# A change to a kernel

A Trainium2 kernel in raw Bass. Each change is traced through the code before it is run; then its result is given, and at the end why.

## The inputs

From the reference program:

~~~python
kernel_name = 'mk_cond_resid_d4_seqx_r4_8e9143'
~~~

The reference program's inputs, by name, type and shape:

~~~text
x: float32 [16, 256, 256]
itok_B_0_7: int32 [16]
condB_zX: float32 [16]
condB_zY: float32 [16]
condB_zR: float32 [16]
fside_BxSxS_0: float32 [16, 256, 256]
itok_B_18_1004: int32 [16]
itok_B_0_2: int32 [16]
L0_cond_weight: float32 [8, 256, 256]
L0_cond_bias: float32 [8, 256]
L2_cond_Wq: float32 [256, 256]
L2_cond_bq: float32 [256]
L2_cond_Wk: float32 [256, 256]
L2_cond_bk: float32 [256]
L2_cond_Wv: float32 [256, 256]
L2_cond_bv: float32 [256]
L2_cond_Wo: float32 [256, 256]
L2_cond_bo: float32 [256]
L2_cond_b_prev: float32 [1, 1, 256]
L2_cond_b_self: float32 [1, 1, 256]
L3_cond_wi: float32 [5, 256, 1024]
L3_cond_wo: float32 [5, 1024, 256]
L3_cond_swi: float32 [2, 256, 1024]
L3_cond_swo: float32 [2, 1024, 256]
L3_cond_g1: float32 [768, 256]
L3_cond_g2: float32 [256, 3]
~~~

## The kernel

This version passes the check below. Parts that the changes do not touch are left out, as marked.

~~~python
from contextlib import ExitStack
import numpy as np
import concourse.bass as bass
from concourse import mybir
ALU = mybir.AluOpType
ACT = mybir.ActivationFunctionType
F32 = mybir.dt.float32
F32R = mybir.dt.float32r
BF16 = mybir.dt.bfloat16
F16 = mybir.dt.float16
I32 = mybir.dt.int32
AX_X = mybir.AxisListType.X
P = 128
B = 16
S = 256
D = 256
C = D // P
H = 16
DH = D // H
SCALE = 1.0 / DH ** 0.5
HALF = H // 2
F = 1024
FC = F // P
NE = 3
CHOSEN = 2
STEPS = 4
LSTEPS = NE * STEPS
VW = 3 * DH + 1
ROWS_MAX = 3 * DH + 1
# ... lines 30 to 54 stand in the diff
def in_turn(i, names=BODY):
    for name in names:
# ... lines 57 to 67 stand in the diff
        return
    eng.wait_ge(sem, value)
def build(nc, x, side, seq_len, subject, label, z, w0, b0, wqkvo, vecs, wi, wo, swi, swo,
          g1, g2, consts, iota, out):
    with ExitStack() as ctx:
        def sb(name, shape, dt=F32):
            return ctx.enter_context(nc.sbuf_tensor(name, shape, dt))
        def bank(name):
            return ctx.enter_context(nc.psum_tensor(name, [P, 512], F32))
        def sem(name):
            return ctx.enter_context(nc.semaphore(name))
        exp_hi = sb("exp_hi", [P, NE, 2 * C * F], F32R)
        exp_lo = sb("exp_lo", [P, NE, 2 * C * F], F32R)
# ... lines 81 to 83 left out
        gate1 = sb("gate1", [P, NE * C, D])
        gate2 = sb("gate2", [P, C, 3])
        ident = sb("ident", [P, P])
        head_ones = sb("head_ones", [P, C * H])
        lap_mats = sb("lap_mats", [P, 4 * P], F32R)
        vec = sb("vec", [P, C, NVEC])
        ebias = sb("ebias", [P, 3, C])
# ... lines 91 to 95 left out
        x_nat = sb("x_nat", [P, C, D])
        s_nat = sb("s_nat", [P, C, D])
        w0_nat = sb("w0_nat", [P, C, D])
# ... lines 99 to 109 stand in the diff
        s_lo = sb("s_lo", [P, C, S], F32R)
        p_hi = sb("p_hi", [P, C, S], F32R)
# ... lines 112 to 119 stand in the diff
        x3_lo = sb("x3_lo", [P, C, S], F32R)
        q_rows = sb("q_rows", [P, HALF, S], F32R)
        k_rows = sb("k_rows", [P, HALF, S], F32R)
        v_self = sb("v_self", [P, C, D])
        v_cols = sb("v_cols", [P, C, H, VW], BF16)
        s_self = sb("s_self", [P, C, H])
        s_max = sb("s_max", [P, C, H])
        d_self = sb("d_self", [P, C, H])
        p_self = sb("p_self", [P, C, H])
        max_rows = sb("max_rows", [H, 2, S], F32R)
        mask_rows = max_rows[:, 0, :]
        prob = sb("prob", [P, NPROB, 2 * S])
        prob_hi = sb("prob_hi", [P, NPROB, 2 * S], F16)
        prob_lo = sb("prob_lo", [P, NPROB, 2 * S], F16)
        den = sb("den", [P, C, H])
        hid_hi = sb("hid_hi", [P, 2, 2 * S], F32R)
# ... lines 136 to 142 stand in the diff
        pv_bank = [bank("pv0"), bank("pv1")]
        hid_bank = [bank("hid0"), bank("hid1")]
        out_bank = [bank("out0"), bank("out1")]
# ... lines 146 to 155 left out
        small_in = sem("small_in")
        raw_in = sem("raw_in")
        filled = sem("filled")
# ... lines 159 to 165 stand in the diff
        k_placed = sem("k_placed")
        mask_placed = sem("mask_placed")
        max_placed = sem("max_placed")
# ... lines 169 to 176 left out
        pv_done = sem("pv_done")
# ... lines 178 to 183 left out
        wo_done = sem("wo_done")
# ... lines 185 to 191 left out
        e_out_done = sem("e_out_done")
        gate_done = sem("gate_done")
        gate_relu = sem("gate_relu")
# ... lines 195 to 200 stand in the diff
        early_link = sem("early_link")
        attention_link = sem("attention_link")
        wo_link = sem("wo_link")
        rest_link = sem("rest_link")
        def front_psum(name):
            return front_bank[USE[name] % 2]
        def chunked(t):
            return t[:, :].rearrange("p (c t) -> p c t", c=C)
        def wait_filled(eng, i, name):
            wait(eng, filled, NU, i, USE[name] + 1)
        def wait_freed_dve(eng, i, name):
            wait(eng, freed_dve, len(DVE_ORDER), i, DVE_ORDER.index(name) + 1)
# ... lines 213 to 219 stand in the diff
        def expert_w(part, e):
            w_in = part[:, e, 0:C * F].rearrange("p (k f) -> p k f", k=C)
# ... lines 222 to 225 left out
        def _(sp):
# ... lines 227 to 234 left out
            def load_small(b, who):
                sp.dma_start(b0_sb[:, :], b0[bass.ds(who, 1)].rearrange("o p c -> (o p) c")).then_inc(small_in, 16)
                sp.dma_start(z_sb[:, :], z[bass.ds(b, 1)].to_broadcast([P, 3])).then_inc(small_in, 16)
# ... lines 238 to 240 left out
            def load_wo(kind):
                sp.dma_start(raw[:, :].rearrange("p (f d) -> p f d", d=D),
                             wo[bass.ds(kind, 1)].rearrange("o (f p) d -> p (o f) d", p=P)).then_inc(raw_in, 16)
# ... lines 244 to 250 left out
            def place(rows, part, first_row, done):
                for e in range(2):
                    sp.dma_start(rows[64 * e + first_row:64 * e + first_row + DH, :, :].bitcast(F32),
                                 part[64 * e:64 * e + 64, :, :].bitcast(F32)).then_inc(done, 16)
            def stage(name, i):
                first = isinstance(i, int) and i == 0
                if name == "xT":
                    nxt = (i + 1) % B
                    wait_filled(sp, i, "xT")
# ... lines 260 to 263 left out
                elif name == "wT":
                    who = chooser(subject_sb, (i + 1) % B, w0.shape[0])
                    wait_filled(sp, i, "wT")
                    load_w0(who)
                elif name == "sT":
                    wait_filled(sp, i, "sT")
# ... lines 270 to 273 left out
                elif name == "q":
                    wait(sp, hi_done, NHI, i, HI_OF["q"])
                    place(q_rows, p_hi, 0, q_placed)
                    place(q_rows, p_hi, 2 * DH, q_placed)
                elif name == "lap":
                    wait_freed_dve(sp, i, "q")
                    place(q_rows, p_lo, DH, q_placed)
# ... lines 281 to 283 left out
                    if first:
                        sp.wait_ge(w_split, 2)
# ... lines 286 to 295 stand in the diff
                elif name == "mT":
                    wait_freed_dve(sp, i, "mT")
# ... lines 298 to 305 left out
                elif name == "wo_load":
                    kind = chooser(label_sb, i, wo.shape[0])
                    wait(sp, w_split, PARTS, i, 5)
                    load_wo(kind)
                elif name == "out1":
# ... lines 311 to 323 left out
            sp.dma_start(vec[:, :, :], vecs).then_inc(consts_in, 16)
            sp.dma_start(e_out[:, 0, :, :].rearrange("p c t -> p (c t)"), consts[:, P:5 * P]).then_inc(consts_in, 16)
            sp.dma_start(head_ones[:, :], consts[:, 5 * P:5 * P + C * H]).then_inc(consts_in, 16)
            sp.dma_start(iota_sb[:, :], iota).then_inc(consts_in, 16)
            sp.dma_start(len_sb[:, :], seq_len).then_inc(consts_in, 16)
            sp.dma_start(gate1[:, :, :], g1.rearrange("(k p) f -> p k f", p=P)).then_inc(consts_in, 16)
            sp.dma_start(gate2[:, :, :], g2.rearrange("(k p) f -> p k f", p=P)).then_inc(consts_in, 16)
# ... lines 331 to 349 left out
            sp.wait_ge(small_in, 32 * (B + 1))
            sp.wait_ge(stored, 16 * (B + 1))
        @block.tensor
        def _(pe):
# ... lines 354 to 357 left out
            def linear(n):
                return (lin_hi[:, n, :].rearrange("p (k f) -> p k f", k=C),
                        lin_lo[:, n, :].rearrange("p (k f) -> p k f", k=C))
            def feature_major(psum, w, a_hi, a_lo):
                for c in range(C):
                    for k in range(C):
                        last = product(psum[:, c * S:(c + 1) * S], w[0][:, k, c * P:(c + 1) * P],
                                       w[1][:, k, c * P:(c + 1) * P], a_hi[:, k, :], a_lo[:, k, :], k == 0, k == C - 1)
                return last
# ... lines 367 to 378 left out
            def open_bank(i, name):
                u, seq = USE[name] - 2, i
                if u < 0:
                    u, seq = u + NU, i - 1
                (wait_freed_act if USES[u] in ACT_FREES else wait_freed_dve)(pe, seq, USES[u])
                return front_bank[USE[name] % 2]
            def attend(i, h):
# ... lines 386 to 397 left out
                last.then_inc(pv_done, 1)
            def front(name, i):
# ... lines 400 to 413 left out
                elif name == "x1":
                    wait_freed_dve(pe, i, "wT")
                    last = feature_major(psum, (p_hi, p_lo), x_hi, x_lo)
                elif name == "ks":
                    wait_freed_dve(pe, i, "sT")
                    last = feature_major(psum, linear(1), s_hi, s_lo)
                elif name == "q":
                    last = feature_major(psum, linear(0), s_hi, s_lo)
                elif name == "lap":
# ... lines 423 to 429 left out
                        nc.tensor.matmul(acc, across, x_hi[:, 1 - c, :], start=False, stop=False)
                        last = nc.tensor.matmul(acc, across, x_lo[:, 1 - c, :], start=False, stop=True)
# ... lines 432 to 438 stand in the diff
                                                    head_ones[:, c * H:(c + 1) * H], start=(c == 0), stop=(c == C - 1))
                elif name == "kp":
                    wait(pe, x2_split, 1, i, 1)
                    last = feature_major(psum, linear(1), x_hi, x_lo)
                elif name == "vp":
                    last = token_major(psum, linear(2), x_hi, x_lo)
                elif name[0] == "S":
                    h = int(name[1:])
                    if h == 0:
                        wait(pe, q_placed, 16 * 6, i, 16 * 6)
                        wait(pe, k_placed, 16 * 6, i, 16 * 6)
                        wait(pe, mask_placed, 16, i, 16)
                    at, slot = 64 * (h // HALF), h % HALF
                    for t in range(C):
                        last = nc.tensor.matmul(psum[:, t * S:(t + 1) * S], q_rows[at:at + ROWS_MAX, slot, t * P:(t + 1) * P],
                                                k_rows[at:at + ROWS_MAX, slot, :], start=True, stop=True)
                elif name == "mT":
                    wait(pe, max_done, 1, i, 1)
                    for t in range(C):
                        last = nc.tensor.transpose(psum[0:H, t * P:(t + 1) * P], s_max[:, t, :], ident[:, :])
# ... lines 459 to 487 left out
            def project(s, j):
# ... lines 489 to 491 left out
                if s and s % STEPS == 0:
                    wait(pe, e_out_done, NE, j, e)
                for f in range(2):
                    n = 2 * (s % STEPS) + f
                    if e == CHOSEN and f == 0:
                        wait(pe, w_split, PARTS, j, 6 + s % STEPS)
                    for c in range(C):
                        last = product(out_bank[c][:, 0:S], hi[:, n, c * P:(c + 1) * P], lo[:, n, c * P:(c + 1) * P],
# ... lines 500 to 502 left out
            def rest(name, j):
                if name == "aT":
                    wait(pe, att_done, 1, j, 1)
# ... lines 506 to 528 stand in the diff
                    t = int(name[3])
                    if t == 0:
                        wait(pe, mixed, 1, j, 1)
                    wait(pe, hid_split, LSTEPS, j, LSTEPS - 1 + t)
                    for c in range(C):
                        last = nc.tensor.transpose(hid_bank[t][:, c * P:(c + 1) * P],
                                                   e_out[:, CHOSEN, c, t * P:(t + 1) * P], ident[:, :])
# ... lines 536 to 538 left out
            for c in range(C):
                for k in range(C):
                    at = k * D + c * P
                    nc.tensor.matmul(pv_bank[0][:, c:c + 1], raw[:, at:at + P], vec[:, k, B_SELF:B_SELF + 1],
                                     start=(k == 0), stop=(k == C - 1))
            for c in range(C):
                for k in range(C):
                    at = C * D + k * D + c * P
                    last = nc.tensor.matmul(pv_bank[0][:, 2 + 2 * c:4 + 2 * c], raw[:, at:at + P],
                                            vec[:, k, B_PREV:B_PREV + 2], start=(k == 0), stop=(k == C - 1))
# ... lines 549 to 556 left out
            for i in range(FIRST):
                for name, seq in in_turn(i):
                    stage(name, seq)
            with pe.Fori(FIRST, LAST) as i:
                for name, seq in in_turn(i):
                    stage(name, seq)
            for i in range(LAST, B + 2):
                for name, seq in in_turn(i):
                    stage(name, seq)
        @block.scalar
        def _(act):
            def round_hi(i, name, dst, bias=None):
                wait_filled(act, i, name)
                psum = chunked(front_psum(name))
                if bias is None:
                    last = nc.scalar.activation(dst[:, :, :], psum, ACT.Copy)
                else:
                    for c in range(C):
                        last = nc.scalar.activation(dst[:, c, :], psum[:, c, :], ACT.Identity, bias=bias[:, c:c + 1])
# ... lines 576 to 589 stand in the diff
                    for c in range(C):
                        last = nc.scalar.activation(ksT[:, c, :], psum[:, c, :], ACT.Identity, bias=ebias[:, 1, c:c + 1])
                    last.then_inc(freed_act, 1)
# ... lines 593 to 600 stand in the diff
                elif name == "vp":
                    wait_filled(act, i, name)
                    psum = chunked(front_psum(name))
                    for t in range(C):
                        last = nc.scalar.activation(v_cols[:, t, :, 0:DH], psum[:, t, :].rearrange("p (h d) -> p h d", d=DH), ACT.Copy)
                    last.then_inc(v_hi, 1)
                elif name == "mT":
                    wait(act, d_self_done, 1, i, 1)
                    nc.scalar.activation(p_self[:, :, :], d_self[:, :, :], ACT.Exp, scale=SCALE).then_inc(p_self_done, 1)
                elif name[0] == "E":
                    h = int(name[1:])
                    wait_filled(act, i, name)
# ... lines 613 to 622 stand in the diff
                nc.scalar.activation(exp_hi[:, CHOSEN, first:last], raw[:, at:at + last - first], ACT.Copy).then_inc(chosen_hi, 1)
            def keep_output(e, j):
                wait(act, step_done, LSTEPS, j, (e + 1) * STEPS)
                for c in range(C):
                    last = nc.scalar.activation(e_out[:, e, c, :], out_bank[c][:, 0:S], ACT.Copy)
                last.then_inc(e_out_done, 1)
# ... lines 629 to 637 stand in the diff
                elif name[:-1] == "wo_part":
                    n, size = int(name[-1]), C * F // STEPS
                    chosen_hi_part(C * F + n * size, C * F + (n + 1) * size, 2, j)
                elif name[0] == "H":
# ... lines 642 to 645 left out
                    nc.scalar.activation(hid_hi[:, s % 2, :], hid_bank[s % 2][:, :], ACT.Relu).then_inc(hid_hi_done, 1)
                elif name[0] == "P" and int(name[1:]) % STEPS == STEPS - 1:
                    keep_output(int(name[1:]) // STEPS, j)
# ... lines 649 to 654 stand in the diff
                    if t == 0:
                        wait(act, stored, 16, j, 16)
                    nc.scalar.activation(out_nat[:, t, :], hid_bank[t][:, 0:D], ACT.Copy).then_inc(out_copied, 1)
            act.wait_ge(consts_set, 4)
            act.wait_ge(rows_set, 3)
            def stage(name, seq):
                if name in USE:
                    front(name, seq)
                else:
                    rest(name, seq)
            for i in range(FIRST):
                for name, seq in in_turn(i):
                    stage(name, seq)
            with act.Fori(FIRST, LAST) as i:
                for name, seq in in_turn(i):
                    stage(name, seq)
            for i in range(LAST, B + 2):
                for name, seq in in_turn(i):
                    stage(name, seq)
        @block.vector
        def _(dve):
            link_sems = {"early": early_link, "attention": attention_link, "wo": wo_link, "rest": rest_link}
            linked = dict.fromkeys(LINKS, 0)
            def link(ins, stretch, seq):
                linked[stretch] += 1
                ins.then_inc(link_sems[stretch], 1)
                wait(dve, link_sems[stretch], LINKS[stretch], seq, linked[stretch])
            def lo_part(i, name, hi, lo, bias=None):
                wait(dve, hi_done, NHI, i, HI_OF[name])
                psum = chunked(front_psum(name))
                if bias is None:
                    return nc.vector.tensor_tensor(lo[:, :, :], psum, hi[:, :, :].bitcast(F32), ALU.subtract)
                for c in range(C):
                    last = nc.vector.scalar_tensor_tensor(lo[:, c, :], psum[:, c, :], bias[:, c:c + 1],
                                                          hi[:, c, :].bitcast(F32), ALU.add, ALU.subtract)
                return last
            def front(name, i):
                def linkf(ins):
                    link(ins, "early" if name in EARLY else "attention", i)
                def split(src, hi, lo):
                    linkf(nc.vector.tensor_copy(hi[:, :, :], src[:, :, :]))
                    return nc.vector.tensor_tensor(lo[:, :, :], src[:, :, :], hi[:, :, :].bitcast(F32), ALU.subtract)
                psum = chunked(front_psum(name)) if name in USE else None
                if name == "xT":
                    lo_part(i, name, x_hi, x_lo).then_inc(freed_dve, 1)
                elif name == "wT":
# ... lines 701 to 722 stand in the diff
                    nc.vector.scalar_tensor_tensor(react[:, :, :], psum, z_sb[:, 0:1], react[:, :, :],
                                                   ALU.mult, ALU.add).then_inc(freed_dve, 1)
# ... lines 725 to 744 stand in the diff
                        nc.vector.tensor_tensor(v_rest[:, t, :].rearrange("p (h d) -> p h d", d=DH), v, first, ALU.subtract)
                        last = nc.vector.tensor_tensor(second, v, first, ALU.subtract)
                    last.then_inc(freed_dve, 1)
                    for c in range(C):
                        nc.vector.tensor_scalar(x2b[:, c, :], react[:, c, :], vec[:, c, BO:BO + 1], None, ALU.add)
                elif name[0] == "S":
                    h = int(name[1:])
                    wait_filled(dve, i, name)
                    nc.vector.tensor_reduce(s_max[:, :, h:h + 1], psum, AX_X, ALU.max).then_inc(freed_dve, 1)
                    if h == H - 1:
# ... lines 755 to 757 left out
                        nc.vector.tensor_tensor(d_self[:, :, :], s_self[:, :, :], s_max[:, :, :], ALU.subtract
                                                ).then_inc(d_self_done, 1)
                elif name == "mT":
                    wait_filled(dve, i, name)
                    rows = front_psum(name)[0:H, 0:S]
# ... lines 763 to 771 stand in the diff
                    half = 0 if name == "E9" else 1
                    wait(dve, pv_done, H, i, HALF * (half + 1))
                    wait(dve, own_done, 1, i, 1)
                    heads = slice(HALF * half, HALF * (half + 1))
                    cols = slice(HALF * DH * half, HALF * DH * (half + 1))
                    for t in range(C):
                        sums = pv_bank[t][:, 0:HALF * VW].rearrange("p (h w) -> p h w", w=VW)
                        nc.vector.tensor_reduce(att[:, t, cols].rearrange("p (h d) -> p h d", d=DH),
                                                sums[:, :, 0:3 * DH].rearrange("p h (g d) -> p h d g", g=3), AX_X, ALU.add)
                        last = nc.vector.tensor_tensor(den[:, t, heads], sums[:, :, 3 * DH], p_self[:, t, heads], ALU.add)
                    last.then_inc(pv_freed, 1)
                    wait(dve, pv_freed, 2, i, half + 1)
                    nc.vector.tensor_tensor(att[:, :, cols], att[:, :, cols], v_self[:, :, cols], ALU.add)
                    linkf(nc.vector.reciprocal(den[:, :, heads], den[:, :, heads]))
                    for t in range(C):
                        by_head = att[:, t, cols].rearrange("p (h d) -> p h d", d=DH)
                        last = nc.vector.tensor_tensor(by_head, by_head, den[:, t, heads].unsqueeze(2).to_broadcast([P, HALF, DH]),
                                                       ALU.mult)
                    if half == 1:
                        last.then_inc(att_done, 1)
            def rest(name, j):
                def linke(ins):
                    link(ins, "wo" if name == "wo" else "rest", j)
                if name == "aT":
# ... lines 796 to 806 stand in the diff
                elif name[0] == "H":
                    s = int(name[1:])
# ... lines 809 to 835 stand in the diff
                        rest(name, seq)
                assert all(n in (0, LINKS[stretch]) for stretch, n in linked.items()), linked
# ... lines 838 to 840 left out
            nc.vector.tensor_tensor(lin_lo[:, :, :].rearrange("p n f -> p (n f)"), raw[:, :],
                                    lin_hi[:, :, :].rearrange("p n f -> p (n f)").bitcast(F32), ALU.subtract).then_inc(lin_split, 1)
            dve.wait_ge(consts_in, 16 * 10)
            nc.vector.tensor_copy(lap_mats[:, :], e_out[:, 0, :, :].rearrange("p c t -> p (c t)")).then_inc(consts_set, 1)
            nc.vector.tensor_copy(len_f[:, :], len_sb[:, :]).then_inc(consts_set, 1)
            dve.wait_ge(consts_set, 3)
            nc.vector.tensor_scalar(mask_rows, iota_sb[:, :], len_f[:, :], MASKED, ALU.is_ge, ALU.mult).then_inc(mask_set, 1)
            dve.wait_ge(bias_done, 1)
            nc.vector.tensor_tensor(ebias[:, 0, :], pv_bank[0][:, 0:2], vec[:, :, BQ], ALU.add)
            nc.vector.tensor_tensor(ebias[:, 1, :], pv_bank[0][:, 3:6:2], vec[:, :, BK], ALU.add)
            nc.vector.tensor_tensor(ebias[:, 2, :], pv_bank[0][:, 2:6:2], vec[:, :, BK], ALU.add).then_inc(consts_set, 1)
# ... lines 852 to 859 left out
        def _(pool):
            def split_shared(n):
# ... lines 862 to 865 left out
                nc.gpsimd.tensor_tensor(exp_lo[:, n // 2, cols], raw[:, :], exp_hi[:, n // 2, cols].bitcast(F32),
                                        ALU.subtract).then_inc(w_split, 1)
            def split_chosen(first, last, n, j):
                wait(pool, chosen_hi, PARTS, j, n)
                at = first % (C * F)
                nc.gpsimd.tensor_tensor(exp_lo[:, CHOSEN, first:last], raw[:, at:at + last - first],
                                        exp_hi[:, CHOSEN, first:last].bitcast(F32), ALU.subtract).then_inc(w_split, 1)
            def stage(name, i):
                first = isinstance(i, int) and i == 0
                if first and name in ("xT", "sT", "lap", "S0"):
                    split_shared(("xT", "sT", "lap", "S0").index(name))
                elif name == "wi_part":
                    split_chosen(0, C * F, 1, i)
# ... lines 879 to 884 stand in the diff
                        second, third = (v_cols[:, t, :, n * DH:(n + 1) * DH] for n in (1, 2))
                        last = nc.gpsimd.tensor_tensor(third, v_rest[:, t, :].rearrange("p (h d) -> p h d", d=DH), second, ALU.subtract)
                    last.then_inc(v_split, 1)
                elif name == "mT":
                    wait(pool, p_self_done, 1, i, 1)
# ... lines 890 to 896 stand in the diff
                                            ALU.subtract).then_inc(prob_split_pool, 1)
            nc.gpsimd.memset(q_rows[:, :, :].bitcast(F32), 1.0).then_inc(rows_set, 1)
            nc.gpsimd.memset(k_rows[:, :, :].bitcast(F32), 1.0).then_inc(rows_set, 1)
            nc.gpsimd.memset(v_cols[:, :, :, :], 1.0).then_inc(rows_set, 1)
            pool.wait_ge(rows_set, 3)
            for i in range(FIRST):
                for name, seq in in_turn(i):
                    stage(name, seq)
            with pool.Fori(FIRST, LAST) as i:
                for name, seq in in_turn(i):
                    stage(name, seq)
            for i in range(LAST, B + 2):
                for name, seq in in_turn(i):
                    stage(name, seq)
def kernel(**inputs):
    import concourse.bacc as bacc
    from concourse.bass_utils import run_bass_kernel_spmd as run
    a = {k: np.ascontiguousarray(v) for k, v in inputs.items()}
# ... lines 915 to 923 left out
    lap = np.zeros((D, D), np.float32)
    for m in range(D):
        lap[m, m] = -2.0
# ... lines 927 to 950 left out
~~~

## The check

Each version is built for the chip and then run in the instruction-level simulator with its race detector on. The run must end, and the outputs must be finite and agree with the reference within bounds. A version can fail by a data race, a semaphore race, a deadlock, NaN or inf, wrong values, a read of memory that it has not written, or a refusal by the build. The simulator fills memory that was never written with NaN and refuses most reads of bytes that still belong to an earlier tile.

## Change 1, to the kernel above

~~~diff
--- before.py
+++ after.py
@@ -30,25 +30,30 @@
 ROWS_EXP = ROWS_MAX + 2
 MASKED = -1.0e30
 EARLY = ["xT", "wT", "sT", "x1", "ks", "q", "lap", "vs"]
-ATTENTION = (["kp", "self", "vp"] + [f"S{h}" for h in range(H)] + ["mT"] + [f"E{h}" for h in range(H)])
+ATTENTION = (["kp", "vp", "self"] + [f"S{h}" for h in range(H)] + ["mT"] + [f"E{h}" for h in range(H)])
 USES = EARLY + ATTENTION
 USE = {name: n for n, name in enumerate(USES)}
 NU = len(USES)
 assert NU % 2 == 0
 ACT_FREES = {"ks", "vs"} | {f"E{h}" for h in range(H)}
 ACT_ORDER = [x for x in USES if x in ACT_FREES]
-def own_order(names):
-    return [x for name in names if name != "q" for x in ([name, "q"] if name == "lap" else [name])]
-DVE_ORDER = [x for x in own_order(USES) if x not in ACT_FREES]
+DVE_ORDER = [x for x in USES if x not in ACT_FREES and x != "q"]
+DVE_ORDER.insert(DVE_ORDER.index("lap") + 1, "q")
 HI_OF = {name: n + 1 for n, name in enumerate(["xT", "wT", "sT", "q", "kp"])}
 NHI = len(HI_OF)
-STEP = [("kp", ""), ("self", ""), ("vp", "H0 H1 P0"), ("S1", "H2 wo_part0"), ("S3", "P1 wo_part1"), ("S5", "H3 wo_part2"),
-        ("S7", "P2 wo_part3"), ("S9", "H4"), ("S11", "P3"), ("S13", "H5"), ("S15", "P4 H6"), ("mT", "P5 H7 P6"),
-        ("E1", "H8"), ("E3", "P7"), ("E5", "H9"), ("E7", "P8"), ("E9", "H10"), ("E11", "P9"), ("E13", "H11"), ("E15", "P10"),
-        ("pvend", ""), ("xT", "P11"), ("wT", ""), ("sT", "att gate"), ("x1", ""), ("ks", "wi_part logits"), ("q", "aT"),
-        ("lap", "mix"), ("vs", "wo wo_load out0 out1")]
+STEP = [("kp", ""), ("vp", "H0"), ("self", "H1 P0"), ("S1", "H2 wo_part0"), ("S3", "P1 wo_part1"), ("S5", "H3 wo_part2"),
+        ("S7", "P2 wo_part3"), ("S9", "H4"), ("S11", "P3"), ("S13", "H5"), ("S15", "gate0 P4 H6"), ("mT", "P5 H7 P6"),
+        ("E1", "H8"), ("E3", "P7"), ("E5", "H9"), ("E7", "gate1 P8"), ("E9", "H10"), ("E11", "P9"), ("E13", "H11"), ("E15", "P10"),
+        ("pvend", ""), ("xT", "P11"), ("wT", ""), ("sT", "att gate2"), ("x1", "aT"), ("ks", "logits"), ("q", "mix"),
+        ("lap", "wo"), ("vs", "wi_part wo_load out0 out1")]
+DVE_LATER = {"H2": "S2", "H3": "S6", "H4": "S10", "H5": "S14"}
 AFTER = {name: rest.split() for name, rest in STEP}
 BODY = [x for stage in ATTENTION + ["pvend"] + EARLY for x in [stage] + AFTER.get(stage, [])]
+DVE_BODY = [x for x in BODY if x != "q"]
+DVE_BODY.insert(DVE_BODY.index("lap") + 1, "q")
+for name, later in DVE_LATER.items():
+    DVE_BODY.remove(name)
+    DVE_BODY.insert(DVE_BODY.index(later) + 1, name)
 LAG = {x: 0 if x in EARLY else 1 if x in ATTENTION + ["pvend", "att", "aT", "wo", "wi_part", "wo_load"] else 2 for x in BODY}
 PARTS = 5
 FIRST, LAST = 2, B
@@ -57,11 +62,11 @@
         if not isinstance(i, int) or 0 <= i - LAG[name] < B:
             yield name, i - LAG[name]
 NPROB = 3
-DVE_LO = [h for h in range(H) if h % 2]
-N_LO_DVE = [sum(g in DVE_LO for g in range(h + 1)) for h in range(H)]
+DVE_PARTS = [h for h in range(H) if h % 2]
+N_LO_DVE = [sum(g in DVE_PARTS for g in range(h + 1)) for h in range(H)]
 N_LO_POOL = [h + 1 - N_LO_DVE[h] for h in range(H)]
 BQ, BK, BO, BV, B_PREV, B_SELF, NVEC = range(7)
-LINKS = {"early": 7, "attention": 3, "wo": 2, "rest": 6}
+LINKS = {"early": 5, "attention": 3 + H // 2, "wo": 2, "rest": 4}
 def wait(eng, sem, per_turn, turn, n):
     value = turn * per_turn + n
     if isinstance(value, int) and value <= 0:
@@ -99,11 +104,11 @@
         b0_sb = sb("b0_sb", [P, C])
         z_sb = sb("z_sb", [P, 3])
         z_neg = sb("z_neg", [P, 1])
-        z_one = sb("z_one", [P, 1])
+        z_mid = sb("z_mid", [P, 1])
         x1T = sb("x1T", [P, C, S])
         att = sb("att", [P, C, D])
-        att_hi = sb("att_hi", [P, C, S], F32R)
-        att_lo = sb("att_lo", [P, C, S], F32R)
+        ak_hi = sb("ak_hi", [P, C, S], F32R)
+        ak_lo = sb("ak_lo", [P, C, S], F32R)
         x_hi = sb("x_hi", [P, C, S], F32R)
         x_lo = sb("x_lo", [P, C, S], F32R)
         s_hi = sb("s_hi", [P, C, S], F32R)
@@ -112,8 +117,8 @@
         p_lo = sb("p_lo", [P, C, S], F32R)
         ksT = sb("ksT", [P, C, S])
         react = sb("react", [P, C, S])
-        lapy = sb("lapy", [P, C, S])
-        v_rest = lapy
+        beside = sb("beside", [P, C, S])
+        v_rest = beside
         x2b = sb("x2b", [P, C, S])
         x3T = sb("x3T", [P, C, S])
         x3_hi = sb("x3_hi", [P, C, S], F32R)
@@ -136,7 +141,7 @@
         hid_lo = sb("hid_lo", [P, 2, 2 * S], F32R)
         e_out = sb("e_out", [P, NE, C, S])
         gate_h = sb("gate_h", [P, C, P])
-        gate_s = sb("gate_s", [P, 12])
+        gate_s = sb("gate_s", [P, 12 + C])
         out_nat = sb("out_nat", [P, C, D])
         mask_dram = nc.dram_tensor("mask_scratch", (B, S), F32R, kind="Internal").ap()
         front_bank = [bank("front0"), bank("front1")]
@@ -159,7 +164,12 @@
         freed_act = sem("freed_act")
         freed_dve = sem("freed_dve")
         hi_done = sem("hi_done")
+        z_set = sem("z_set")
         x1_split = sem("x1_split")
+        beside_done = sem("beside_done")
+        react_done = sem("react_done")
+        q_summed = sem("q_summed")
+        qk_done = sem("qk_done")
         x2_split = sem("x2_split")
         x3_split = sem("x3_split")
         q_placed = sem("q_placed")
@@ -195,6 +205,10 @@
         logits_done = sem("logits_done")
         logits_read = sem("logits_read")
         gate_exp = sem("gate_exp")
+        gate_set = sem("gate_set")
+        scaled = sem("scaled")
+        x3_read = sem("x3_read")
+        mix_link = sem("mix_link")
         mixed = sem("mixed")
         out_copied = sem("out_copied")
         stored = sem("stored")
@@ -213,7 +227,7 @@
         def wait_freed_act(eng, i, name):
             wait(eng, freed_act, len(ACT_ORDER), i, ACT_ORDER.index(name) + 1)
         def wait_prob_split(eng, i, h):
-            if h in DVE_LO:
+            if h in DVE_PARTS:
                 wait(eng, prob_split_dve, N_LO_DVE[-1], i, N_LO_DVE[h])
             elif h >= 0:
                 wait(eng, prob_split_pool, N_LO_POOL[-1], i, N_LO_POOL[h])
@@ -286,10 +300,10 @@
                         load_shared(2)
                 elif name == "kp":
                     wait(sp, hi_done, NHI, i, HI_OF["kp"])
-                    place(k_rows, p_hi, 0, k_placed)
-                    place(k_rows, p_hi, DH, k_placed)
+                    place(k_rows, ak_hi, 0, k_placed)
+                    place(k_rows, ak_hi, DH, k_placed)
                     wait_freed_dve(sp, i, "kp")
-                    place(k_rows, p_lo, 2 * DH, k_placed)
+                    place(k_rows, ak_lo, 2 * DH, k_placed)
                 elif name == "vp" and first:
                     sp.wait_ge(w_split, 3)
                     load_shared(3)
@@ -432,7 +446,7 @@
                 elif name == "vs":
                     last = token_major(psum, linear(2), s_hi, s_lo)
                 elif name == "self":
-                    wait_freed_dve(pe, i, "q")
+                    wait(pe, qk_done, 1, i, 1)
                     for t in range(C):
                         for c in range(C):
                             last = nc.tensor.matmul(psum[:, t * H:(t + 1) * H], ksT[:, c, t * P:(t + 1) * P],
@@ -506,23 +520,24 @@
                     transposed(pv_bank[0], att).then_inc(att_turned, 1)
                 elif name == "wo":
                     wait(pe, att_split, 1, j, 1)
-                    feature_major(pv_bank[1], linear(3), att_hi, att_lo).then_inc(wo_done, 1)
+                    feature_major(pv_bank[1], linear(3), ak_hi, ak_lo).then_inc(wo_done, 1)
                 elif name[0] == "H":
                     hidden(int(name[1:]), j)
                 elif name[0] == "P":
                     project(int(name[1:]), j)
-                elif name == "gate":
-                    wait(pe, e_out_done, NE, j, NE)
-                    for c in range(C):
-                        for n in range(NE * C):
-                            e = (CHOSEN, 0, 1)[n // C]
-                            last = nc.tensor.matmul(out_bank[0][:, c:c + 1], gate1[:, n, c * P:(c + 1) * P],
-                                                    e_out[:, e, n % C, 0:1], start=(n == 0), stop=(n == NE * C - 1))
-                    last.then_inc(gate_done, 1)
+                elif name[:-1] == "gate":
+                    e = int(name[-1])
+                    wait(pe, e_out_done, NE, j, e + 1)
+                    for c in range(C):
+                        for k in range(C):
+                            last = nc.tensor.matmul(out_bank[c][:, S + e:S + e + 1], gate1[:, (e + 1) % NE * C + k, c * P:(c + 1) * P],
+                                                    e_out[:, e, k, 0:1], start=(k == 0), stop=(k == C - 1))
+                    if e == NE - 1:
+                        last.then_inc(gate_done, 1)
                 elif name == "logits":
                     wait(pe, gate_relu, 1, j, 1)
                     for c in range(C):
-                        last = nc.tensor.matmul(out_bank[1][:, 0:3], gate_h[:, c, :], gate2[:, c, :],
+                        last = nc.tensor.matmul(out_bank[0][:, 0:3], gate_h[:, c, :], gate2[:, c, :],
                                                 start=(c == 0), stop=(c == C - 1))
                     last.then_inc(logits_done, 1)
                 elif name in ("out0", "out1"):
@@ -576,14 +591,20 @@
                 last.then_inc(hi_done, 1)
             def front(name, i):
                 if name == "xT":
+                    wait(act, small_in, 32, i, 32)
                     wait_filled(act, i, name)
-                    nc.scalar.activation(x1T[:, :, :], chunked(front_psum(name)), ACT.Copy)
+                    psum = chunked(front_psum(name))
+                    for c in range(C):
+                        nc.scalar.activation(x1T[:, c, :], psum[:, c, :], ACT.Identity, bias=b0_sb[:, c:c + 1])
                     round_hi(i, name, x_hi)
                 elif name == "wT":
-                    wait(act, k_placed, 16 * 6, i - 1, 16 * 6)
                     round_hi(i, name, p_hi)
                 elif name == "sT":
                     round_hi(i, name, s_hi)
+                elif name == "x1":
+                    wait_freed_dve(act, i, name)
+                    nc.scalar.activation(react[:, :, :], x1T[:, :, :], ACT.Identity, bias=z_mid[:, :], scale=z_neg[:, :]
+                                         ).then_inc(react_done, 1)
                 elif name == "ks":
                     wait_filled(act, i, name)
                     psum = chunked(front_psum(name))
@@ -593,8 +614,7 @@
                 elif name == "q":
                     round_hi(i, name, p_hi, ebias[:, 0, :])
                 elif name == "kp":
-                    wait(act, q_placed, 16 * 6, i, 16 * 6)
-                    round_hi(i, name, p_hi, ebias[:, 2, :])
+                    round_hi(i, name, ak_hi, ebias[:, 2, :])
                 elif name == "vs":
                     wait_filled(act, i, name)
                     nc.scalar.activation(v_self[:, :, :], chunked(front_psum(name)), ACT.Copy).then_inc(freed_act, 1)
@@ -613,10 +633,12 @@
                     if h >= NPROB:
                         wait_prob_split(act, i, h - NPROB)
                     psum = front_psum(name)
-                    nc.scalar.activation(prob[:, h % NPROB, :], psum[:, :], ACT.Exp, scale=SCALE)
-                    if h >= NPROB:
-                        wait(act, pv_done, H, i, h - NPROB + 1)
-                    nc.scalar.activation(prob_hi[:, h % NPROB, :], psum[:, :], ACT.Exp, scale=SCALE).then_inc(freed_act, 1)
+                    last = nc.scalar.activation(prob[:, h % NPROB, :], psum[:, :], ACT.Exp, scale=SCALE)
+                    if h not in DVE_PARTS:
+                        if h >= NPROB:
+                            wait(act, pv_done, H, i, h - NPROB + 1)
+                        last = nc.scalar.activation(prob_hi[:, h % NPROB, :], psum[:, :], ACT.Exp, scale=SCALE)
+                    last.then_inc(freed_act, 1)
             def chosen_hi_part(first, last, loaded, j):
                 wait(act, raw_in, 32, j, 16 * (4 + loaded))
                 at = first % (C * F)
@@ -629,9 +651,10 @@
             def rest(name, j):
                 if name == "aT":
                     wait(act, att_turned, 1, j, 1)
+                    wait(act, k_placed, 16 * 6, j, 16 * 6)
                     psum = chunked(pv_bank[0])
                     for c in range(C):
-                        last = nc.scalar.activation(att_hi[:, c, :], psum[:, c, :], ACT.Identity, bias=vec[:, c, BV:BV + 1])
+                        last = nc.scalar.activation(ak_hi[:, c, :], psum[:, c, :], ACT.Identity, bias=vec[:, c, BV:BV + 1])
                     last.then_inc(att_hi_done, 1)
                 elif name == "wi_part":
                     chosen_hi_part(0, C * F, 1, j)
@@ -649,6 +672,11 @@
                 elif name == "logits":
                     wait(act, logits_read, 1, j, 1)
                     nc.scalar.activation(gate_s[:, 4:7], gate_s[:, 1:4], ACT.Exp).then_inc(gate_exp, 1)
+                elif name == "mix":
+                    wait(act, gate_set, 1, j, 1)
+                    for e in (CHOSEN, 0, 1):
+                        n = 9 + (e + 1) % NE
+                        nc.scalar.activation(e_out[:, e, :, :], e_out[:, e, :, :], ACT.Copy, scale=gate_s[:, n:n + 1]).then_inc(scaled, 1)
                 elif name in ("out0", "out1"):
                     t = int(name[3])
                     wait(act, hid_filled, LSTEPS + C, j, LSTEPS + t + 1)
@@ -701,22 +729,19 @@
                     lo_part(i, name, p_hi, p_lo).then_inc(freed_dve, 1)
                 elif name == "sT":
                     lo_part(i, name, s_hi, s_lo).then_inc(freed_dve, 1)
+                    wait(dve, small_in, 32, i, 32)
+                    nc.vector.tensor_scalar(z_neg[:, :], z_sb[:, 2:3], -1.0, None, ALU.mult)
+                    linkf(nc.vector.scalar_tensor_tensor(z_mid[:, :], z_sb[:, 1:2], -2.0, z_sb[:, 2:3], ALU.mult, ALU.add))
+                    nc.vector.tensor_scalar(z_mid[:, :], z_mid[:, :], 1.0, None, ALU.add)
                 elif name == "x1":
                     wait_filled(dve, i, name)
-                    wait(dve, small_in, 32, i, 32)
-                    nc.vector.tensor_scalar(z_neg[:, :], z_sb[:, 2:3], -1.0, None, ALU.mult)
-                    nc.vector.tensor_scalar(z_one[:, :], z_sb[:, 2:3], 1.0, None, ALU.add)
-                    nc.vector.scalar_tensor_tensor(x1T[:, 0, :], psum[:, 0, :], b0_sb[:, 0:1], x1T[:, 0, :], ALU.add, ALU.add)
-                    nc.vector.scalar_tensor_tensor(x1T[:, 1, :], psum[:, 1, :], b0_sb[:, 1:2], x1T[:, 1, :],
-                                                   ALU.add, ALU.add).then_inc(freed_dve, 1)
+                    nc.vector.tensor_tensor(x1T[:, :, :], psum, x1T[:, :, :], ALU.add).then_inc(freed_dve, 1)
                     wait_freed_dve(dve, i, name)
                     split(x1T, x_hi, x_lo).then_inc(x1_split, 1)
-                    nc.vector.tensor_tensor(lapy[:, :, 1:S - 1], x1T[:, :, 0:S - 2], x1T[:, :, 2:S], ALU.add)
-                    linkf(nc.vector.tensor_scalar(lapy[:, :, 0:S:S - 1], x1T[:, :, 1:S - 1:S - 3], 2.0, None, ALU.mult))
-                    linkf(nc.vector.scalar_tensor_tensor(lapy[:, :, :], x1T[:, :, :], -2.0, lapy[:, :, :], ALU.mult, ALU.add))
-                    linkf(nc.vector.tensor_scalar(react[:, :, :], x1T[:, :, :], z_neg[:, :], z_one[:, :], ALU.mult, ALU.add))
+                    wait(dve, react_done, 1, i, 1)
                     linkf(nc.vector.tensor_tensor(react[:, :, :], react[:, :, :], x1T[:, :, :], ALU.mult))
-                    linkf(nc.vector.scalar_tensor_tensor(react[:, :, :], lapy[:, :, :], z_sb[:, 1:2], react[:, :, :],
+                    wait(dve, beside_done, 1, i, 1)
+                    linkf(nc.vector.scalar_tensor_tensor(react[:, :, :], beside[:, :, :], z_sb[:, 1:2], react[:, :, :],
                                                          ALU.mult, ALU.add))
                 elif name == "lap":
                     wait_filled(dve, i, name)
@@ -725,20 +750,16 @@
                     wait_freed_dve(dve, i, name)
                     split(react, x_hi, x_lo).then_inc(x2_split, 1)
                 elif name == "q":
-                    lo_part(i, name, p_hi, p_lo, ebias[:, 0, :])
-                    wait_freed_act(dve, i, "ks")
-                    for c in range(C):
-                        last = nc.vector.scalar_tensor_tensor(ksT[:, c, :], psum[:, c, :], ebias[:, 0, c:c + 1],
-                                                              ksT[:, c, :], ALU.add, ALU.mult)
-                    last.then_inc(freed_dve, 1)
+                    lo_part(i, name, p_hi, p_lo, ebias[:, 0, :]).then_inc(freed_dve, 1)
                 elif name == "self":
                     wait_filled(dve, i, name)
                     nc.vector.tensor_copy(s_self[:, :, :], front_psum(name)[:, 0:C * H].rearrange("p (t h) -> p t h", h=H)
                                           ).then_inc(freed_dve, 1)
                 elif name == "kp":
-                    lo_part(i, name, p_hi, p_lo, ebias[:, 2, :]).then_inc(freed_dve, 1)
+                    lo_part(i, name, ak_hi, ak_lo, ebias[:, 2, :]).then_inc(freed_dve, 1)
                 elif name == "vp":
                     wait(dve, v_hi, 1, i, 1)
+                    wait(dve, qk_done, 1, i, 1)
                     for t in range(C):
                         v = psum[:, t, :].rearrange("p (h d) -> p h d", d=DH)
                         first, second = (v_cols[:, t, :, n * DH:(n + 1) * DH] for n in range(2))
@@ -763,9 +784,12 @@
                     linkf(nc.vector.tensor_scalar(max_rows[:, 0, :], rows, -1.0, None, ALU.mult))
                     nc.vector.scalar_tensor_tensor(max_rows[:, 1, :], rows, -1.0, max_rows[:, 0, :].bitcast(F32),
                                                    ALU.mult, ALU.subtract).then_inc(freed_dve, 1)
-                if name[0] == "E" and int(name[1:]) in DVE_LO:
+                if name[0] == "E" and int(name[1:]) in DVE_PARTS:
                     h = int(name[1:])
                     wait_freed_act(dve, i, name)
+                    if h >= NPROB:
+                        wait(dve, pv_done, H, i, h - NPROB + 1)
+                    linkf(nc.vector.tensor_copy(prob_hi[:, h % NPROB, :], prob[:, h % NPROB, :]))
                     nc.vector.tensor_tensor(prob_lo[:, h % NPROB, :], prob[:, h % NPROB, :], prob_hi[:, h % NPROB, :],
                                             ALU.subtract).then_inc(prob_split_dve, 1)
                 if name in ("E9", "att"):
@@ -796,11 +820,12 @@
                     wait(dve, att_hi_done, 1, j, 1)
                     psum = chunked(pv_bank[0])
                     for c in range(C):
-                        last = nc.vector.scalar_tensor_tensor(att_lo[:, c, :], psum[:, c, :], vec[:, c, BV:BV + 1],
-                                                              att_hi[:, c, :].bitcast(F32), ALU.add, ALU.subtract)
+                        last = nc.vector.scalar_tensor_tensor(ak_lo[:, c, :], psum[:, c, :], vec[:, c, BV:BV + 1],
+                                                              ak_hi[:, c, :].bitcast(F32), ALU.add, ALU.subtract)
                     last.then_inc(att_split, 1)
                 elif name == "wo":
                     wait(dve, wo_done, 1, j, 1)
+                    wait(dve, x3_read, 1, j, 0)
                     linke(nc.vector.tensor_tensor(x3T[:, :, :], chunked(pv_bank[1]), x2b[:, :, :], ALU.add))
                     linke(nc.vector.tensor_copy(x3_hi[:, :, :], x3T[:, :, :]))
                     nc.vector.tensor_tensor(x3_lo[:, :, :], x3T[:, :, :], x3_hi[:, :, :].bitcast(F32), ALU.subtract).then_inc(x3_split, 1)
@@ -809,27 +834,27 @@
                     wait(dve, hid_hi_done, LSTEPS, j, s + 1)
                     nc.vector.scalar_tensor_tensor(hid_lo[:, s % 2, :], hid_bank[s % 2][:, :], 0.0,
                                                    hid_hi[:, s % 2, :].bitcast(F32), ALU.max, ALU.subtract).then_inc(hid_split, 1)
-                elif name == "gate":
+                elif name == "gate2":
                     wait(dve, gate_done, 1, j, 1)
-                    nc.vector.tensor_scalar(gate_h[:, :, :], out_bank[0][:, 0:C].unsqueeze(2).to_broadcast([P, C, P]), 0.0, None,
-                                            ALU.max).then_inc(gate_relu, 1)
+                    for c in range(C):
+                        last = nc.vector.tensor_reduce(gate_s[:, 12 + c:13 + c], out_bank[c][:, S:S + NE], AX_X, ALU.add)
+                    linke(last)
+                    for c in range(C):
+                        last = nc.vector.tensor_scalar(gate_h[:, c, :], gate_s[:, 12 + c:13 + c].to_broadcast([P, P]), 0.0, None, ALU.max)
+                    last.then_inc(gate_relu, 1)
                 elif name == "logits":
                     wait(dve, logits_done, 1, j, 1)
-                    linke(nc.vector.tensor_reduce(gate_s[:, 0:1], out_bank[1][:, 0:3], AX_X, ALU.max))
-                    nc.vector.tensor_scalar(gate_s[:, 1:4], out_bank[1][:, 0:3], gate_s[:, 0:1], None, ALU.subtract
+                    linke(nc.vector.tensor_reduce(gate_s[:, 0:1], out_bank[0][:, 0:3], AX_X, ALU.max))
+                    nc.vector.tensor_scalar(gate_s[:, 1:4], out_bank[0][:, 0:3], gate_s[:, 0:1], None, ALU.subtract
                                             ).then_inc(logits_read, 1)
                 elif name == "mix":
                     wait(dve, gate_exp, 1, j, 1)
                     linke(nc.vector.tensor_reduce(gate_s[:, 7:8], gate_s[:, 4:7], AX_X, ALU.add))
                     linke(nc.vector.reciprocal(gate_s[:, 8:9], gate_s[:, 7:8]))
-                    linke(nc.vector.tensor_scalar(gate_s[:, 9:12], gate_s[:, 4:7], gate_s[:, 8:9], None, ALU.mult))
-                    y = e_out[:, CHOSEN, :, :]
-                    linke(nc.vector.scalar_tensor_tensor(y, y, gate_s[:, 9:10], x3T[:, :, :], ALU.mult, ALU.add))
-                    linke(nc.vector.scalar_tensor_tensor(y, e_out[:, 0, :, :], gate_s[:, 10:11], y, ALU.mult, ALU.add))
-                    nc.vector.scalar_tensor_tensor(y, e_out[:, 1, :, :], gate_s[:, 11:12], y, ALU.mult, ALU.add).then_inc(mixed, 1)
+                    nc.vector.tensor_scalar(gate_s[:, 9:12], gate_s[:, 4:7], gate_s[:, 8:9], None, ALU.mult).then_inc(gate_set, 1)
             def turn(i):
                 linked.update(dict.fromkeys(LINKS, 0))
-                for name, seq in in_turn(i, own_order(BODY)):
+                for name, seq in in_turn(i, DVE_BODY):
                     if name in USE or name in ("pvend", "att"):
                         front(name, seq)
                     else:
@@ -879,6 +904,26 @@
                 elif name[:-1] == "wo_part":
                     n, size = int(name[-1]), C * F // STEPS
                     split_chosen(C * F + n * size, C * F + (n + 1) * size, 2 + n, i)
+                elif name == "x1":
+                    wait_freed_dve(pool, i, "x1")
+                    nc.gpsimd.tensor_tensor(beside[:, :, 1:S - 1], x1T[:, :, 0:S - 2], x1T[:, :, 2:S], ALU.add)
+                    ends = x1T[:, :, 1:S - 1:S - 3]
+                    nc.gpsimd.tensor_tensor(beside[:, :, 0:S:S - 1], ends, ends, ALU.add).then_inc(beside_done, 1)
+                elif name == "vs":
+                    wait_freed_dve(pool, i, "q")
+                    nc.gpsimd.tensor_tensor(beside[:, :, :], p_hi[:, :, :].bitcast(F32), p_lo[:, :, :].bitcast(F32), ALU.add
+                                            ).then_inc(q_summed, 1)
+                    wait_freed_act(pool, i, "ks")
+                    wait(pool, q_summed, 1, i, 1)
+                    nc.gpsimd.tensor_tensor(ksT[:, :, :], ksT[:, :, :], beside[:, :, :], ALU.mult).then_inc(qk_done, 1)
+                elif name == "mix":
+                    y = e_out[:, CHOSEN, :, :]
+                    wait(pool, scaled, NE, i, 1)
+                    nc.gpsimd.tensor_tensor(y, y, x3T[:, :, :], ALU.add).then_inc(x3_read, 1)
+                    for n in range(2):
+                        wait(pool, scaled, NE, i, 2 + n)
+                        wait(pool, x3_read if n == 0 else mix_link, 1, i, 1)
+                        nc.gpsimd.tensor_tensor(y, y, e_out[:, n, :, :], ALU.add).then_inc((mix_link, mixed)[n], 1)
                 elif name == "vp":
                     wait_freed_dve(pool, i, "vp")
                     for t in range(C):
@@ -890,7 +935,7 @@
                     own = v_self[:, :, :].rearrange("p t (h d) -> p (t h) d", d=DH)
                     nc.gpsimd.tensor_tensor(own, own, p_self[:, :, :].rearrange("p t h -> p (t h)").unsqueeze(2).to_broadcast([P, C * H, DH]),
                                             ALU.mult).then_inc(own_done, 1)
-                elif name[0] == "E" and int(name[1:]) not in DVE_LO:
+                elif name[0] == "E" and int(name[1:]) not in DVE_PARTS:
                     h = int(name[1:])
                     wait_freed_act(pool, i, name)
                     nc.gpsimd.tensor_tensor(prob_lo[:, h % NPROB, :], prob[:, h % NPROB, :], prob_hi[:, h % NPROB, :],
~~~

### Trace

1. Hunks in order.
   - Schedule: `vp` precedes `self`; `DVE_BODY`, `DVE_LATER`; three gate stages; later `wi_part`.
   - `LINKS` becomes 5, 11, 2, 4.
   - Buffers: `z_mid`, `ak_hi/ak_lo` (from `att_hi/att_lo`, now also for kp), `beside` (from `lapy`), `gate_s` 14 wide.
   - Nine semaphores are added; `z_set` has no user.
   - SP: kp is placed from `ak_*`. PE: `self` waits `qk_done`; gate columns S..S+2 of both `out_bank`s; logits go in `out_bank[0]`.
   - ACT: b0 folded into `x1T`, `react` affine, odd `prob_hi` dropped, `mix` scaling, two waits removed.
   - DVE: shorter x1 and q, odd `prob_hi` copy, `gate2`, shorter mix, `x3_read` wait.
   - Pool: neighbour sum, q times ks, final mix.

2. Link counts. Early: sT one, x1 three (split, product, sum), lap one, giving 5. Attention: mT one, two reciprocals, eight odd E copies, giving 11 = `3 + H // 2`. wo 2. Rest: gate2 1, logits 1, mix 2, giving 4. gate2, logits and mix all have lag 2, so edge turns see 0 or 4. The assertion holds.

3. Banks. The `USE` numbers are kp 8, vp 9, self 10, S0 11. `open_bank` makes vp wait on vs (ACT), self on kp, S0 on vp (DVE). `DVE_ORDER` is xT wT sT x1 lap q kp vp self ..., matching the issue order in `DVE_BODY`, with one `freed_dve` increment each. q now increments on `lo_part`, its only remaining PSUM read on DVE. PE vs needs q freed, and DVE's lap before it needs nothing from vs.

4. Removed waits. Does wT(i+1) overwrite `p_hi` while it is still read? SP's copies: PE S0(i) waits `q_placed` 96. Pool's read: PE self(i) waits `qk_done`. Both precede PE's wT, whose `filled` gates ACT, and `p_lo` follows through `hi_done`. kp no longer writes `p_hi`, so its `q_placed` wait has no purpose. For `ak_hi`, aT waits `wait(act, k_placed, 16 * 6, j, 16 * 6)`; three places of two DMAs give exactly 96. The next kp write waits for `filled` after PE's wo read. `ak_lo` follows through `att_hi_done` and `hi_done`.

5. x1 values. `x1T` starts as x+b0 and DVE adds PSUM. `z_mid` = 1+z2-2z1, so `react*x1T` = (1+z2-2z1)x - z2 x². Adding z1*beside reproduces the old formula. `1:S-1:S-3` is 1 and 254, doubled into 0 and 255. The values agree.

6. x1 ordering. `z_mid` is linked once, then rewritten; ACT reads it after `freed_dve` of x1, a later DVE increment. The Trainium skill gives VectorE as strict FIFO and has updates fire at completion. Its rewrite at sT(i+1) follows DVE's `react_done` wait. ACT's `react` write follows DVE x1, hence x2b's read in vp(i-1). `x1T` is read by Pool under `beside_done`, by ACT under `react_done`; DVE waits for both before lap, and the next xT fill is downstream of that. The `load_small` call sites are left out; ACT's `b0_sb` read precedes the old DVE x1 and lap reads of that load.

7. `beside` has three uses. DVE's sum reads it; Pool vs rewrites it after `wait_freed_dve(pool, i, "q")`, which is later on DVE. Pool's product waits `q_summed`, the wait needed between Pool instructions. DVE's vp writes `v_rest` only after `wait(dve, qk_done, 1, i, 1)`. Pool x1(i+1) rewrites it after Pool vp's read on the same partitions, and `v_split` users precede that turn's early part. `hi + lo` is q with bias; times `ksT` it is the old product.

8. Odd heads. Head 3, slot 0: ACT's `prob` write waits Pool's split of head 0. DVE then waits `freed_act` and `pv_done` >= 1, copies, links, subtracts. Head 4, slot 1: ACT waits DVE's split of head 1 and `pv_done` 2. Head 15 waits `pv_done` 13, the threshold ACT used before. Head 1 of the next turn reuses head 13's slot; DVE's `att` waited `pv_done` 16. Could PE read `prob_hi` before the copy? The body of `attend` is left out, so its wait cannot be inspected; `wait_prob_split` covers both halves if used before them. No fault shows.

9. Gates in a bank with projections. The Trainium skill says a first matmul clears the written bits, not the data, of the whole bank in its quadrants. Does gate0 break an open sum? It follows P3 (S11) and precedes P4, with `e_out_done` 1 awaited; gate1 sits between P7 and P8; gate2 follows P11. No group is open. P4's start leaves column S data intact. Columns S..S+2 are 256..258, in range. Chunk `(e + 1) % NE * C + k` maps expert 2 to 0, 0 to 1, 1 to 2, as before. The reduce is linked before `gate_h`, and logits waits `gate_relu`, so `out_bank[0]` is free.

10. Mix. `scaled` 1, 2, 3 are experts 2, 0, 1 with `gate_s` columns 9, 10, 11, matching the former weights. Pool adds x3T, then waits `x3_read`, then `mix_link`, so each in-place add follows its predecessor. DVE wo(j) waits `x3_read` >= j, which mix(j-1) supplies earlier in that turn; j=0 needs none. Next turn's `keep_output(0)` is behind PE's wait on `mixed`. Operands are SBUF, legal for GpSimd; a per-partition scale on a Copy activation is within the stated ACTIVATE form.

11. Deadlock. ACT: x1, aT, ks, logits, q, mix. DVE: gate2, x1, aT, logits, mix, lap, q, wo. PE: gate2, x1, aT, ks, logits, q, lap, wo. DVE x1 needs ACT x1 and Pool x1, both dependent only on DVE's earlier increment. ACT mix needs DVE mix, which needs ACT logits, earlier. Pool order x1, mix, vs, wi_part is consistent. H2..H5 on DVE after S2, S6, S10, S14 precede P2..P5 at S7, S11, S15, mT, and PE S14 needs no H5 split. No cycle.

12. Forecast: no failing access was found. The riskiest new sharing is `beside`, closed by DVE's `qk_done` wait in vp and Pool's wait for q; `ak_hi` is closed by ACT's `k_placed` wait. Residual risk lies in the unseen `attend` and load lines. The version is expected to pass.

Verdict before the run: it passes the check (chance of passing: 83 in 100).

### Result

The version passed the check.

## Why change 1 passed

A near version failed with a data race:

~~~text
PsumBankConflict: PSUM bank conflict (core 0): DVE READ(front0) and the earlier Activation READ(front0) both use PSUM bank 0, partitions 0-31, and nothing orders them: the earlier instruction is Activation instruction #3 and engine DVE is only synchronized with Activation instructions through #1.
Prior Instruction I-2849 : ACT Activation out=[dt.float32@x1T_set+256:[[512, 128], [1, 256]]] in=[dt.float32@front0_set+256:[[512, 128], [1, 256]], dt.float32@b0_sb_set+1:[[2, 128], [1, 1]], 1, 0] func=ActivationFunctionType.Identity  update:S[xb_done]++1
[cut]
~~~

From that version to this one (the hunks that bear on the fault; 5 others are left out):

~~~diff
--- before.py
+++ after.py
@@ -165,5 +165,4 @@
         freed_dve = sem("freed_dve")
         hi_done = sem("hi_done")
-        xb_done = sem("xb_done")
         z_set = sem("z_set")
         x1_split = sem("x1_split")
@@ -593,10 +592,10 @@
             def front(name, i):
                 if name == "xT":
+                    wait(act, small_in, 32, i, 32)
+                    wait_filled(act, i, name)
+                    psum = chunked(front_psum(name))
+                    for c in range(C):
+                        nc.scalar.activation(x1T[:, c, :], psum[:, c, :], ACT.Identity, bias=b0_sb[:, c:c + 1])
                     round_hi(i, name, x_hi)
-                    wait(act, small_in, 32, i, 32)
-                    psum = chunked(front_psum(name))
-                    for c in range(C):
-                        last = nc.scalar.activation(x1T[:, c, :], psum[:, c, :], ACT.Identity, bias=b0_sb[:, c:c + 1])
-                    last.then_inc(xb_done, 1)
                 elif name == "wT":
                     round_hi(i, name, p_hi)
~~~

The easiest place to break is bank `front0` in the `xT` stage, read by both ScalarE and VectorE. ScalarE reads it three times: two `x1T` activations and the `round_hi` Copy. VectorE's `lo_part` reads it after only `wait(dve, hi_done, NHI, i, HI_OF[name])`. Here the `x1T` activations stand before `round_hi(i, name, x_hi)`, so the `hi_done` increment sits on the last ScalarE read. ScalarE runs strict FIFO, so that one wait covers all three.

The near version put `round_hi` first. The `x1T` reads came second and third, under `xb_done`. Its message fits that count: DVE is synchronized "through #1" (the Copy), while #3 is the Identity with `b0_sb_set+1` that updates `xb_done`. The DVE instruction is not named in the shown text; it is likely `lo_part` for `xT`.

The rule is in the PSUM page and the message: two engines may not touch one bank and 32-partition quadrant unordered, even both reading.

The other five hunks between the two versions are not printed, so nothing is concluded from them here.

On a chip. No chip run of this version is shown, and a pass in the simulator leaves that open.

The trace in hindsight. The forecast was right. What decided it was the closing of sharing and order in steps 3, 4, 6, 7, 9 and 10. The trace did not examine the place the near version exposed: step 3 checks who frees the front banks, and step 6 follows the `x1T` data, but neither asks whether VectorE's `xT` read of `front0` is ordered after ScalarE's new `x1T` reads. `hi_done` closes it. Step 8 rested on the left-out body of `attend`, and step 6 on left-out load sites; the pass settles both for the simulator.

To carry over. When a change makes one engine read a PSUM bank several times before another engine reads it, check that what the second engine waits on covers the last of those reads, since two reads of one bank and quadrant conflict too.
